# A change to a kernel

A Trainium2 kernel in Tile for eight cores. Each change is traced through the code before it is run; then its result is given, and at the end why.

## The inputs

From the reference program:

~~~python
kernel_name = 'mk_adaln_d1_jaxref_r4_593f93'
~~~

The reference program's inputs, by name, type and shape, before any split over the cores:

~~~text
L0_attn_hidden_states: bfloat16 [4, 512, 512]
L0_attn_q_w: bfloat16 [512, 512]
L0_attn_q_b: bfloat16 [512]
L0_attn_k_w: bfloat16 [512, 512]
L0_attn_k_b: bfloat16 [512]
L0_attn_v_w: bfloat16 [512, 512]
L0_attn_v_b: bfloat16 [512]
L0_attn_o_w: bfloat16 [512, 512]
L0_attn_o_b: bfloat16 [512]
L0_ffn_W1: bfloat16 [2048, 512]
L0_ffn_W2: bfloat16 [512, 2048]
L0_ffn_W3: bfloat16 [2048, 512]
L0_c: bfloat16 [4, 512]
L0_wmod: bfloat16 [512, 3072]
~~~

## The kernel

This version passes the check below.

~~~python
import ml_dtypes
import numpy as np
import concourse.bass as bass
import concourse.tile as tile
from concourse import mybir
BF = mybir.dt.bfloat16
F32 = mybir.dt.float32
ACTF = mybir.ActivationFunctionType
OP = mybir.AluOpType
P = 128
ALL = ("core_a", "core_b", "hbm")
def input_shard_spec():
    return {
        "L0_attn_hidden_states": (("core_a", "core_b"), "hbm", None),
        "L0_attn_q_w": (ALL, None),
        "L0_attn_k_w": (ALL, None),
        "L0_attn_v_w": (ALL, None),
        "L0_attn_o_w": (ALL, None),
        "L0_ffn_W1": (ALL, None),
        "L0_ffn_W2": (ALL, None),
        "L0_ffn_W3": (ALL, None),
        "L0_wmod": (None, ALL),
    }
def _hadamard(n):
    h = np.ones((1, 1))
    while h.shape[0] < n:
        h = np.block([[h, h], [h, -h]])
    return h
def _consts():
    c = np.zeros((P, 3 * P), np.float32)
    c[:, 0:P] = np.eye(P)
    c[:, P : 2 * P] = np.kron(np.eye(8), _hadamard(16))
    c[:, 2 * P : 3 * P] = _hadamard(P)
    return c.astype(ml_dtypes.bfloat16)
def kernel(tc: tile.TileContext, ins: dict, outs: list) -> None:
    nc = tc.nc
    ET = mybir.EngineType
    with tc.manual_schedule(engines={ET.PE, ET.Activation, ET.DVE, ET.Pool, ET.SP}):
        _body(tc, nc, ins, outs)
def _body(tc, nc, ins, outs):
    out = outs[0]
    x_in = ins["L0_attn_hidden_states"][:, :, :].flatten_outer_dims()
    cst_d = nc.inline_tensor(_consts(), name="cst")
    groups = [list(range(8))]
    V, S, PE = nc.vector, nc.scalar, nc.tensor
    def after(inst, dep):
        tc.add_manual_dep(
            inst.ins,
            dep.ins.name,
            mybir.DependencyInfo(mybir.DependencyClass.Sync, mybir.DependencyReason.DATA),
            reason="late load",
        )
    with tc.sbuf_pool(name="sb", bufs=1) as sb, tc.psum_pool(name="ps", bufs=1) as ps:
        def T(shape, dt, name):
            return sb.tile(shape, dt, name=name)
        def tp(shape):
            return ps.tile(shape, BF, name="tp", tag="tp", bufs=2)
        def mm(shape):
            return ps.tile(shape, F32, name="mm", tag="mm", bufs=6)
        identt = T([P, P], BF, "identt")
        cst = T([P, 2 * P], BF, "cst")
        wk = T([64, 512], BF, "wk")
        wv = T([64, 512], BF, "wv")
        wqo = T([P, 512], BF, "wqo")
        w1 = T([P, 2, 512], BF, "w1")
        w3 = T([P, 2, 512], BF, "w3")
        w2 = T([P, 8, P], BF, "w2")
        wm = T([P, 4, 384], BF, "wm")
        xt = T([P, 2, 512], BF, "xt")
        ct = T([4, 512], BF, "ct")
        qb4 = T([4, P], BF, "qb4")
        kb1 = T([1, 512], BF, "kb1")
        ob1 = T([1, 512], BF, "ob1")
        vbb = T([P, 512], BF, "vbb")
        nc.sync.dma_start(out=wk[:], in_=ins["L0_attn_k_w"][:, :])
        S.dma_start(out=ct[:], in_=ins["L0_c"][:, :])
        nc.sync.dma_start(out=wm[:], in_=ins["L0_wmod"][:, :].rearrange("(k p) c -> p k c", p=P))
        S.dma_start(out=identt[:], in_=cst_d[:, 0:P])
        nc.sync.dma_start(out=xt[:], in_=x_in.rearrange("(t p) d -> p t d", p=P))
        nc.sync.dma_start(out=wv[:], in_=ins["L0_attn_v_w"][:, :])
        nc.sync.dma_start(out=wqo[0:64, :], in_=ins["L0_attn_q_w"][:, :])
        nc.sync.dma_start(out=wqo[64:128, :], in_=ins["L0_attn_o_w"][:, :])
        nc.sync.dma_start(out=kb1[:], in_=ins["L0_attn_k_b"][:].rearrange("(k p) -> k p", k=1))
        nc.sync.dma_start(out=qb4[:], in_=ins["L0_attn_q_b"][:].rearrange("(k p) -> k p", p=P))
        nc.sync.dma_start(out=ob1[:], in_=ins["L0_attn_o_b"][:].rearrange("(k p) -> k p", k=1))
        ident = identt[:]
        bdh = cst[:, 0:P]
        h128 = cst[:, P : 2 * P]
        ones = T([1, P], BF, "ones")
        V.memset(ones[:], 1.0)
        tiny = T([1, 2], F32, "tiny")
        V.memset(tiny[:], 0.0)
        nhalf = T([P, 2], F32, "nhalf")
        V.memset(nhalf[:], -0.5)
        vaug = T([P, 2, 16, 33], BF, "vaug")
        V.memset(vaug[:, :, :, 32:33], 1.0)
        bd = T([P, 4, 4, 33], BF, "bd")
        V.memset(bd[:], 0.0)
        batch = V.snap(V.partition_id() // 2)
        wkT_l = T([P, 4, 64], BF, "wkT_l")
        wvT_l = T([P, 4, 64], BF, "wvT_l")
        wqoT_l = T([P, 2, 4, 64], BF, "wqoT_l")
        w13T_l = [[T([P, 4, P], BF, f"w13T_l{a}{w}") for w in range(2)] for a in range(2)]
        w2T_l = T([P, 16, 64], BF, "w2T_l")
        mod_l = T([P, 3, 4], F32, "mod_l")
        kv_l = T([P, 4, 33], BF, "kv_l")
        ych = [(0, 0, 512), (1, 0, 256), (1, 256, 512)]
        y_l = [T([P, hi - lo], BF, f"y_l{c}") for c, (t, lo, hi) in enumerate(ych)]
        wkT = T([P, 8, 4, 64], BF, "wkT")
        wvT = T([P, 8, 4, 64], BF, "wvT")
        wqT = T([P, 4, 8, 64], BF, "wqT")
        woT = T([P, 8, 4, 64], BF, "woT")
        w13T = [[T([P, 8, 4, P], BF, f"w13T{a}{w}") for w in range(2)] for a in range(2)]
        w2T = T([P, 8, 16, 64], BF, "w2T")
        mod_g = T([P, 8, 3, 4], F32, "mod_g")
        kv_g = T([P, 8, 4, 33], BF, "kv_g")
        y_g = [T([P, 8, hi - lo], BF, f"y_g{c}") for c, (t, lo, hi) in enumerate(ych)]
        with tc.collective(
            replica_groups=groups,
            shared_outs=[t[:] for t in (wkT, wvT, wqT, woT, *w13T[0], *w13T[1], w2T, mod_g, kv_g, *y_g)],
            sems=14,
        ) as cc:
            sems = iter(cc.sems)
            def gather(dst, src, pat):
                s = next(sems)
                inc = cc.remote_dma_broadcast_einops(dst[:], src, remote_sem=s, repeat=pat)
                cc.wait_inc(s, inc, acquire=[dst[:]])
            def copy(eng, dst, src):
                return (V.tensor_copy if eng == 0 else S.copy)(dst, src)
            def prep4(nat, rows, dst, eng):
                pt = tp([P, 4, rows])
                for i in range(4):
                    PE.transpose(pt[:, i, :], nat[:, i * P : (i + 1) * P], ident[0:rows, 0:rows])
                src = pt[:] if len(dst.shape) == 3 else pt[:].rearrange("p a (w c) -> p w a c", w=2)
                return copy(eng, dst, src)
            prep4(wk, 64, wkT_l[:], 0)
            gather(wkT, wkT_l[:], "R p a b -> S p R a b")
            sc = T([4, 512], BF, "sc")
            S.activation(sc[:], ct[:], ACTF.Silu)
            S.activation(tiny[:, 1:2], tiny[:, 0:1], ACTF.Exp)
            scT = T([P, 4, 4], BF, "scT")
            pt = tp([P, 4, 4])
            for k in range(4):
                PE.transpose(pt[:, k, :], sc[:, k * P : (k + 1) * P], ident[0:4, 0:4])
            early = copy(0, scT[:], pt[:])
            pm = mm([P, 3, 4])
            for j in range(3):
                for k in range(4):
                    PE.matmul(pm[:, j, :], wm[:, k, j * P : (j + 1) * P], scT[:, k, :], start=(k == 0), stop=(k == 3))
            copy(1, mod_l[:], pm[:])
            gather(mod_g, mod_l[:], "R p a b -> S p R a b")
            d = nc.sync.dma_start(out=w1[:], in_=ins["L0_ffn_W1"][:, :].rearrange("(a p) i -> p a i", p=P))
            after(d, early)
            prep4(wv, 64, wvT_l[:], 1)
            st1 = T([P, 2, 6], F32, "st1")
            mv1 = T([P, 2, 2], F32, "mv1")
            rs1 = T([P, 2], F32, "rs1")
            n1 = T([P, 2, 512], BF, "n1")
            def ln_stat(src, t, st, mv, rs):
                V.bn_stats(st[:, t, :], src)
                V.bn_aggr(mv[:, t, :], st[:, t, :])
                V.tensor_scalar(rs[:, t : t + 1], mv[:, t, 1:2], 1e-5, None, OP.add)
                nc.gpsimd.tensor_tensor(rs[:, t : t + 1], rs[:, t : t + 1], nhalf[:, t : t + 1], OP.pow)
            def ln_apply(src, dst, t, mv, rs):
                V.tensor_scalar(dst[:, t, :], src, mv[:, t, 0:1], rs[:, t : t + 1], OP.subtract, OP.mult)
            for t in range(2):
                ln_stat(xt[:, t, :], t, st1, mv1, rs1)
            gather(wvT, wvT_l[:], "R p a b -> S p R a b")
            for t in range(2):
                ln_apply(xt[:, t, :], n1, t, mv1, rs1)
            prep4(wqo, P, wqoT_l[:], 1)
            gather(wqT, wqoT_l[:, 0], "R p a c -> S p a R c")
            gather(woT, wqoT_l[:, 1], "R p a c -> S p R a c")
            mod = T([P, 24], F32, "mod")
            mg = mod_g[:].rearrange("p r j b -> p (r j) b")
            V.tensor_copy(mod[:], mg[:, :, bass.ds(batch, 1)].rearrange("p a b -> p (a b)"))
            modv = mod[:].rearrange("p (c i) -> p c i", c=6)
            sc1 = T([P, 2, 4], F32, "sc1")
            V.tensor_scalar(sc1[:], modv[:, 1:5:3, :], 1.0, None, OP.add)
            def make_hT(n_, t, dst, shift_c, which):
                pt = tp([P, 4, P])
                for i in range(4):
                    PE.transpose(pt[:, i, :], n_[:, t, i * P : (i + 1) * P], ident)
                last = None
                for i in range(4):
                    s, b = sc1[:, which, i : i + 1], modv[:, shift_c, i : i + 1]
                    o = dst[:, i, t * P : (t + 1) * P]
                    if i % 2 == 1:
                        last = S.activation(o, pt[:, i, :], ACTF.Identity, bias=b, scale=s)
                    else:
                        V.tensor_scalar(o, pt[:, i, :], s, b, OP.mult, OP.add)
                return last
            hT = T([P, 4, 256], BF, "hT")
            make_hT(n1, 0, hT, 0, 0)
            late = make_hT(n1, 1, hT, 0, 0)
            for dst, src in (
                (vbb[:], ins["L0_attn_v_b"][:].partition_broadcast(P)),
                (w3[:], ins["L0_ffn_W3"][:, :].rearrange("(a p) i -> p a i", p=P)),
                (cst[:], cst_d[:, P : 3 * P]),
                (w2[:], ins["L0_ffn_W2"][:, :].flatten().rearrange("(g p f) -> p g f", p=P, f=P)),
            ):
                after(nc.sync.dma_start(out=dst, in_=src), late)
            kp = T([P, 2, 512], BF, "kp")
            ke = T([P, 2, 512], BF, "ke")
            pks = []
            for t in range(2):
                pk = mm([P, 512])
                pks.append(pk)
                PE.matmul(pk[:], ones[:], kb1[:], start=True, stop=False)
                for i in range(4):
                    PE.matmul(pk[:], hT[:, i, t * P : (t + 1) * P], wkT[:, :, i, :], start=False, stop=(i == 3))
                S.activation(ke[:, t, :], pk[:], ACTF.Relu, scale=-1.0)
                S.activation(ke[:, t, :], ke[:, t, :], ACTF.Exp, scale=-1.0)
            for t in range(2):
                pv = mm([P, 512])
                for i in range(4):
                    PE.matmul(pv[:], hT[:, i, t * P : (t + 1) * P], wvT[:, :, i, :], start=(i == 0), stop=(i == 3))
                V.scalar_tensor_tensor(kp[:, t, :], pks[t][:], 1.0, ke[:, t, :], OP.add, OP.max)
                V.tensor_tensor(vaug[:, t, :, 0:32], pv[:].rearrange("p (h e) -> p h e", e=32), vbb[:].rearrange("p (h e) -> p h e", e=32), OP.add)
            qbc = T([P, 2, 4], F32, "qbc")
            pt = tp([P, 4])
            PE.transpose(pt[:], qb4[:], ident[0:4, 0:4])
            V.tensor_scalar(qbc[:, 0, :], pt[:], -1.0, None, OP.mult)
            V.tensor_scalar(qbc[:, 1, :], pt[:], 1.0, None, OP.add)
            qpT = T([P, 4, 256], BF, "qpT")
            qe = T([P, 4, 256], BF, "qe")
            pqs = {}
            def q_mm(m):
                pq = pqs[m] = mm([P, 256])
                for i in range(4):
                    PE.matmul(pq[:], wqT[:, i, 2 * m : 2 * m + 2, :].rearrange("p r c -> p (r c)"), hT[:, i, :], start=(i == 0), stop=(i == 3))
            def q_evac(m):
                pq = pqs[m]
                S.activation(qe[:, m, :], pq[:], ACTF.Relu, bias=qbc[:, 0, m : m + 1], scale=-1.0)
                S.activation(qe[:, m, :], qe[:, m, :], ACTF.Exp, scale=-1.0)
                V.scalar_tensor_tensor(qpT[:, m, :], pq[:], qbc[:, 1, m : m + 1], qe[:, m, :], OP.add, OP.max)
            q_mm(0)
            q_mm(1)
            pkv = [mm([P, 2, 132]) for _ in range(2)]
            for g in range(4):
                for t in range(2):
                    PE.matmul(pkv[g // 2][:, g % 2, :], kp[:, t, g * P : (g + 1) * P], vaug[:, t, 4 * g : 4 * g + 4, :], start=(t == 0), stop=(t == 1))
            for j in range(4):
                sl = slice(32 * j, 32 * j + 32)
                for hf in range(2):
                    copy(hf, kv_l[sl, 2 * hf : 2 * hf + 2, :], pkv[hf][sl, :, 33 * j : 33 * j + 33])
            gather(kv_g, kv_l[:], "R p a b -> S p R a b")
            q_mm(2)
            q_evac(0)
            q_mm(3)
            q_evac(1)
            gsel = T([P, 2, 4], F32, "gsel")
            gabs = T([P, 2, 4], F32, "gabs")
            gcol = T([P, 4, 4], BF, "gcol")
            ginv = T([P, 4], F32, "ginv")
            gm = modv[:, 2:6:3, :]
            V.tensor_scalar(gsel[:], gm, 0.0, 0.5, OP.is_ge, OP.subtract)
            V.scalar_tensor_tensor(gabs[:], gm, -1.0, gm, OP.mult, OP.max)
            V.tensor_scalar(gabs[:], gabs[:], 0.25, 2.0, OP.max, OP.mult)
            V.tensor_tensor(gcol[:, 0:2, :], gsel[:], gabs[:], OP.mult)
            V.tensor_copy(ginv[:], gcol[:, 1, :])
            V.reciprocal(ginv[:], ginv[:])
            V.tensor_copy(gcol[:, 2, :], ginv[:])
            V.tensor_tensor(gcol[:, 3, :], ginv[:], gcol[:, 2, :], OP.subtract)
            gbc = [T([P, 512], BF if n == 0 else F32, f"gbc{n}") for n in range(3)]
            def gate(n):
                pg = mm([P, 512])
                cols = (n,) if n < 2 else (2, 3)
                for i in range(4):
                    for c in cols:
                        PE.matmul(pg[:, i * P : (i + 1) * P], gcol[:, c, i : i + 1].to_broadcast([P, P]), ident, start=(c == cols[0]), stop=(c == cols[-1]))
                S.copy(gbc[n][:], pg[:])
            gate(0)
            q_evac(2)
            q_evac(3)
            S.activation(tiny[:, 1:2], tiny[:, 0:1], ACTF.Silu)
            gob = T([1, 512], BF, "gob")
            V.tensor_tensor(gob[:], gbc[0][0:1, :], ob1[:], OP.mult)
            wos = T([P, 4, 8, 64], BF, "wos")
            for a in range(2):
                for w, nat in enumerate((w1, w3)):
                    prep4(nat[:, a, :], P, w13T_l[a][w][:], 1)
                    gather(w13T[a][w], w13T_l[a][w][:], "R p a b -> S p R a b")
                    V.tensor_tensor(wos[:, 2 * a + w], woT[:, :, 2 * a + w, :], gbc[0][:].rearrange("p (r c) -> p r c", c=64), OP.mult)
            kvv = kv_g[:].rearrange("p (b s) g e -> p b s g e", s=2)
            for j in range(4):
                sl = slice(32 * j, 32 * j + 32)
                pair = [kvv[sl, bass.ds(batch, 1), s, :, :].rearrange("p b g e -> p (b g) e") for s in range(2)]
                V.tensor_tensor(bd[sl, :, j, :], pair[0], pair[1], OP.add)
            at = T([P, 2, 512], BF, "at")
            atT = T([P, 4, 256], BF, "atT")
            zr = T([P, 2, 16], F32, "zr")
            pas = []
            for t in range(2):
                for hf in range(2):
                    pa = mm([P, 8, 33])
                    pas.append(pa)
                    for g in range(2):
                        gg = 2 * hf + g
                        PE.matmul(pa[:, 4 * g : 4 * g + 4, :], qpT[:, gg, t * P : (t + 1) * P], bd[:, gg, :, :], start=True, stop=True)
            po = [mm([P, 512]) for _ in range(2)]
            for t in range(2):
                PE.matmul(po[t][:], ident, xt[:, t, :], start=True, stop=False)
                PE.matmul(po[t][:], ones[:], gob[:], start=False, stop=False)
            for t in range(2):
                pt = tp([P, 4, P])
                for hf in range(2):
                    pa = pas[2 * t + hf]
                    z = zr[:, t, 8 * hf : 8 * hf + 8]
                    V.tensor_scalar(z, pa[:, :, 32], 1e-6, None, OP.add)
                    V.reciprocal(z, z)
                    V.tensor_tensor(
                        at[:, t, 256 * hf : 256 * hf + 256].rearrange("p (h e) -> p h e", e=32),
                        pa[:, :, 0:32],
                        z.unsqueeze(2).to_broadcast([P, 8, 32]),
                        OP.mult,
                    )
                    for i in (2 * hf, 2 * hf + 1):
                        PE.transpose(pt[:, i, :], at[:, t, i * P : (i + 1) * P], ident)
                S.copy(atT[:, :, t * P : (t + 1) * P], pt[:])
                for i in range(4):
                    PE.matmul(po[t][:], atT[:, i, t * P : (t + 1) * P], wos[:, i], start=False, stop=(i == 3))
            n2 = T([P, 2, 512], BF, "n2")
            st2 = T([P, 2, 6], F32, "st2")
            mv2 = T([P, 2, 2], F32, "mv2")
            rs2 = T([P, 2], F32, "rs2")
            nm2 = T([P, 1], F32, "nm2")
            h2T = T([P, 4, 256], BF, "h2T")
            for t in range(2):
                ln_stat(po[t][:], t, st2, mv2, rs2)
            ln_apply(po[0][:], n2, 0, mv2, rs2)
            V.scalar_tensor_tensor(nm2[:], mv2[:, 1, 0:1], -1.0, rs2[:, 1:2], OP.mult, OP.mult)
            S.activation(n2[:, 1, :], po[1][:], ACTF.Identity, bias=nm2[:], scale=rs2[:, 1:2])
            u = T([P, 1024], BF, "u")
            for c in range(2):
                pu = mm([P, 512])
                for g in range(4):
                    PE.matmul(pu[:, g * P : (g + 1) * P], w2[:, 4 * c + g, :], bdh, start=True, stop=True)
                if c == 0:
                    make_hT(n2, 0, h2T, 3, 1)
                    make_hT(n2, 1, h2T, 3, 1)
                copy(c, u[:, 512 * c : 512 * c + 512], pu[:])
            gate(1)
            gate(2)
            x2g = T([P, 2, 512], BF, "x2g")
            for t in range(2):
                V.tensor_tensor(x2g[:, t, :], po[t][:], gbc[2][:], OP.mult)
            hid = T([P, 16, 256], BF, "hid")
            sl_ = [T([P, 256], BF, f"silu{i}") for i in range(3)]
            order = [(a, r) for a in range(2) for r in range(8)]
            for n, (a, r) in enumerate(order):
                j = 2 * r + a
                pu = mm([P, 2, 256])
                for w in range(2):
                    for i in range(4):
                        PE.matmul(pu[:, w, :], w13T[a][w][:, r, i, :], h2T[:, i, :], start=(i == 0), stop=(i == 3))
                s = sl_[n % 3]
                S.activation(s[:], pu[:, 0, :], ACTF.Silu)
                V.tensor_tensor(hid[:, j, :], s[:], pu[:, 1, :], OP.mult)
                if n < 2:
                    c = n
                    pw = mm([P, 32, 16])
                    PE.matmul(pw[:], h128, u[:, 512 * c : 512 * c + 512], start=True, stop=True)
                    o = w2T_l[:].rearrange("p h d -> p d h")[:, 32 * c : 32 * c + 32, :]
                    S.mul(o, pw[:], 2048.0 ** -0.5)
                if n == 2:
                    gather(w2T, w2T_l[:], "R p a b -> S p R a b")
            acc = [mm([P, 512]) for _ in range(2)]
            for c, (t, lo, hi) in enumerate(ych):
                PE.matmul(acc[t][:, lo:hi], ident, x2g[:, t, lo:hi], start=True, stop=False)
                for n, (a, r) in enumerate(order):
                    j = 2 * r + a
                    PE.matmul(acc[t][:, lo:hi], hid[:, j, t * P : (t + 1) * P], w2T[:, lo // 64 : hi // 64, j, :], start=False, stop=(n == 15))
                V.tensor_tensor(y_l[c][:], acc[t][:, lo:hi], gbc[1][:, lo:hi], OP.mult)
                gather(y_g[c], y_l[c][:], "R p a -> S p R a")
        ov = out[:, :, :].flatten_outer_dims().rearrange("(r t p) d -> t p r d", t=2, p=P)
        for c, (t, lo, hi) in enumerate(ych):
            nc.sync.dma_start(out=ov[t][:, :, lo:hi], in_=y_g[c][:])
~~~

## The check

Each version is built for the chip and then run in the instruction-level simulator with its race detector on. The run must end, and the outputs must be finite and agree with the reference within bounds. A version can fail by a data race, a semaphore race, a deadlock, NaN or inf, wrong values, a read of memory that it has not written, or a refusal by the build. The simulator fills memory that was never written with NaN and refuses most reads of bytes that still belong to an earlier tile. Tile gives a tile its slot at its first write; tiles of one tag take their slots in the order in which the code first writes them, while other ready work may be reordered; a deadlock over slots is found when the kernel is built. The race detector takes semaphore waits and drains, with what follows from them, as order. Queue order serves between TensorE's matmuls and transposes, except in the row-tile case below; on another engine it does not order a compute instruction's write after an earlier compute instruction's read, whatever the distance. It also counts as data races, when nothing orders them, two engines on one PSUM bank and 32-partition quadrant, reads included; two matmuls from different row tiles of one tiling mode into one bank and quadrant; and two Pool instructions in which different Q7 cores both read or both write the same 16 partitions, the cores being counted from each operand's start partition. A wait on an engine's compute instruction covers its earlier compute instructions. Most reads of SBUF or PSUM bytes last written under another tensor's name are refused, padding included.

## Change 1, to the kernel above

~~~diff
--- before.py
+++ after.py
@@ -54,9 +54,11 @@
         def T(shape, dt, name):
             return sb.tile(shape, dt, name=name)
         def tp(shape):
-            return ps.tile(shape, BF, name="tp", tag="tp", bufs=2)
+            return ps.tile(shape, BF, name="mm", tag="mm", bufs=6)
         def mm(shape):
             return ps.tile(shape, F32, name="mm", tag="mm", bufs=6)
+        def res(shape):
+            return ps.tile(shape, F32, name="res", tag="res", bufs=2)
         identt = T([P, P], BF, "identt")
         cst = T([P, 2 * P], BF, "cst")
         wk = T([64, 512], BF, "wk")
@@ -73,9 +75,9 @@
         ob1 = T([1, 512], BF, "ob1")
         vbb = T([P, 512], BF, "vbb")
         nc.sync.dma_start(out=wk[:], in_=ins["L0_attn_k_w"][:, :])
-        S.dma_start(out=ct[:], in_=ins["L0_c"][:, :])
+        S.dma_start(out=identt[:], in_=cst_d[:, 0:P])
+        nc.sync.dma_start(out=ct[:], in_=ins["L0_c"][:, :])
         nc.sync.dma_start(out=wm[:], in_=ins["L0_wmod"][:, :].rearrange("(k p) c -> p k c", p=P))
-        S.dma_start(out=identt[:], in_=cst_d[:, 0:P])
         nc.sync.dma_start(out=xt[:], in_=x_in.rearrange("(t p) d -> p t d", p=P))
         nc.sync.dma_start(out=wv[:], in_=ins["L0_attn_v_w"][:, :])
         nc.sync.dma_start(out=wqo[0:64, :], in_=ins["L0_attn_q_w"][:, :])
@@ -90,12 +92,15 @@
         V.memset(ones[:], 1.0)
         tiny = T([1, 2], F32, "tiny")
         V.memset(tiny[:], 0.0)
+        warm = T([P, 512], BF, "warm")
+        V.memset(warm[:], 0.0)
         nhalf = T([P, 2], F32, "nhalf")
         V.memset(nhalf[:], -0.5)
         vaug = T([P, 2, 16, 33], BF, "vaug")
         V.memset(vaug[:, :, :, 32:33], 1.0)
         bd = T([P, 4, 4, 33], BF, "bd")
         V.memset(bd[:], 0.0)
+        S.activation(tiny[:, 1:2], tiny[:, 0:1], ACTF.Silu)
         batch = V.snap(V.partition_id() // 2)
         wkT_l = T([P, 4, 64], BF, "wkT_l")
         wvT_l = T([P, 4, 64], BF, "wvT_l")
@@ -133,6 +138,11 @@
                     PE.transpose(pt[:, i, :], nat[:, i * P : (i + 1) * P], ident[0:rows, 0:rows])
                 src = pt[:] if len(dst.shape) == 3 else pt[:].rearrange("p a (w c) -> p w a c", w=2)
                 return copy(eng, dst, src)
+            def fill(n):
+                pf = mm([P, 512])
+                for _ in range(n):
+                    PE.matmul(pf[:], warm[:, 0:P], warm[:], start=True, stop=True)
+            fill(4)
             prep4(wk, 64, wkT_l[:], 0)
             gather(wkT, wkT_l[:], "R p a b -> S p R a b")
             sc = T([4, 512], BF, "sc")
@@ -143,14 +153,13 @@
             for k in range(4):
                 PE.transpose(pt[:, k, :], sc[:, k * P : (k + 1) * P], ident[0:4, 0:4])
             early = copy(0, scT[:], pt[:])
+            fill(2)
             pm = mm([P, 3, 4])
             for j in range(3):
                 for k in range(4):
                     PE.matmul(pm[:, j, :], wm[:, k, j * P : (j + 1) * P], scT[:, k, :], start=(k == 0), stop=(k == 3))
             copy(1, mod_l[:], pm[:])
             gather(mod_g, mod_l[:], "R p a b -> S p R a b")
-            d = nc.sync.dma_start(out=w1[:], in_=ins["L0_ffn_W1"][:, :].rearrange("(a p) i -> p a i", p=P))
-            after(d, early)
             prep4(wv, 64, wvT_l[:], 1)
             st1 = T([P, 2, 6], F32, "st1")
             mv1 = T([P, 2, 2], F32, "mv1")
@@ -162,12 +171,14 @@
                 V.tensor_scalar(rs[:, t : t + 1], mv[:, t, 1:2], 1e-5, None, OP.add)
                 nc.gpsimd.tensor_tensor(rs[:, t : t + 1], rs[:, t : t + 1], nhalf[:, t : t + 1], OP.pow)
             def ln_apply(src, dst, t, mv, rs):
-                V.tensor_scalar(dst[:, t, :], src, mv[:, t, 0:1], rs[:, t : t + 1], OP.subtract, OP.mult)
+                return V.tensor_scalar(dst[:, t, :], src, mv[:, t, 0:1], rs[:, t : t + 1], OP.subtract, OP.mult)
             for t in range(2):
                 ln_stat(xt[:, t, :], t, st1, mv1, rs1)
             gather(wvT, wvT_l[:], "R p a b -> S p R a b")
-            for t in range(2):
-                ln_apply(xt[:, t, :], n1, t, mv1, rs1)
+            early = ln_apply(xt[:, 0, :], n1, 0, mv1, rs1)
+            ln_apply(xt[:, 1, :], n1, 1, mv1, rs1)
+            d = nc.sync.dma_start(out=w1[:], in_=ins["L0_ffn_W1"][:, :].rearrange("(a p) i -> p a i", p=P))
+            after(d, early)
             prep4(wqo, P, wqoT_l[:], 1)
             gather(wqT, wqoT_l[:, 0], "R p a c -> S p a R c")
             gather(woT, wqoT_l[:, 1], "R p a c -> S p R a c")
@@ -178,21 +189,24 @@
             sc1 = T([P, 2, 4], F32, "sc1")
             V.tensor_scalar(sc1[:], modv[:, 1:5:3, :], 1.0, None, OP.add)
             def make_hT(n_, t, dst, shift_c, which):
-                pt = tp([P, 4, P])
-                for i in range(4):
-                    PE.transpose(pt[:, i, :], n_[:, t, i * P : (i + 1) * P], ident)
+                pts = [tp([P, 2 + t, P]), tp([P, 2 - t, P])]
+                for i in range(4):
+                    b_ = i >= 2 + t
+                    PE.transpose(pts[b_][:, i - b_ * (2 + t), :], n_[:, t, i * P : (i + 1) * P], ident)
                 last = None
                 for i in range(4):
                     s, b = sc1[:, which, i : i + 1], modv[:, shift_c, i : i + 1]
                     o = dst[:, i, t * P : (t + 1) * P]
-                    if i % 2 == 1:
-                        last = S.activation(o, pt[:, i, :], ACTF.Identity, bias=b, scale=s)
+                    if i >= 2 + t:
+                        last = S.activation(o, pts[1][:, i - 2 - t, :], ACTF.Identity, bias=b, scale=s)
                     else:
-                        V.tensor_scalar(o, pt[:, i, :], s, b, OP.mult, OP.add)
+                        V.tensor_scalar(o, pts[0][:, i, :], s, b, OP.mult, OP.add)
                 return last
+            fill(4)
             hT = T([P, 4, 256], BF, "hT")
             make_hT(n1, 0, hT, 0, 0)
             late = make_hT(n1, 1, hT, 0, 0)
+            fill(1)
             for dst, src in (
                 (vbb[:], ins["L0_attn_v_b"][:].partition_broadcast(P)),
                 (w3[:], ins["L0_ffn_W3"][:, :].rearrange("(a p) i -> p a i", p=P)),
@@ -200,6 +214,19 @@
                 (w2[:], ins["L0_ffn_W2"][:, :].flatten().rearrange("(g p f) -> p g f", p=P, f=P)),
             ):
                 after(nc.sync.dma_start(out=dst, in_=src), late)
+            gsel = T([P, 2, 4], F32, "gsel")
+            gabs = T([P, 2, 4], F32, "gabs")
+            gcol = T([P, 4, 4], BF, "gcol")
+            ginv = T([P, 4], F32, "ginv")
+            gm = modv[:, 2:6:3, :]
+            V.tensor_scalar(gsel[:], gm, 0.0, 0.5, OP.is_ge, OP.subtract)
+            V.scalar_tensor_tensor(gabs[:], gm, -1.0, gm, OP.mult, OP.max)
+            V.tensor_scalar(gabs[:], gabs[:], 0.25, 2.0, OP.max, OP.mult)
+            V.tensor_tensor(gcol[:, 0:2, :], gsel[:], gabs[:], OP.mult)
+            V.tensor_copy(ginv[:], gcol[:, 1, :])
+            V.reciprocal(ginv[:], ginv[:])
+            V.tensor_copy(gcol[:, 2, :], ginv[:])
+            V.tensor_tensor(gcol[:, 3, :], ginv[:], gcol[:, 2, :], OP.subtract)
             kp = T([P, 2, 512], BF, "kp")
             ke = T([P, 2, 512], BF, "ke")
             pks = []
@@ -217,11 +244,6 @@
                     PE.matmul(pv[:], hT[:, i, t * P : (t + 1) * P], wvT[:, :, i, :], start=(i == 0), stop=(i == 3))
                 V.scalar_tensor_tensor(kp[:, t, :], pks[t][:], 1.0, ke[:, t, :], OP.add, OP.max)
                 V.tensor_tensor(vaug[:, t, :, 0:32], pv[:].rearrange("p (h e) -> p h e", e=32), vbb[:].rearrange("p (h e) -> p h e", e=32), OP.add)
-            qbc = T([P, 2, 4], F32, "qbc")
-            pt = tp([P, 4])
-            PE.transpose(pt[:], qb4[:], ident[0:4, 0:4])
-            V.tensor_scalar(qbc[:, 0, :], pt[:], -1.0, None, OP.mult)
-            V.tensor_scalar(qbc[:, 1, :], pt[:], 1.0, None, OP.add)
             qpT = T([P, 4, 256], BF, "qpT")
             qe = T([P, 4, 256], BF, "qe")
             pqs = {}
@@ -234,6 +256,11 @@
                 S.activation(qe[:, m, :], pq[:], ACTF.Relu, bias=qbc[:, 0, m : m + 1], scale=-1.0)
                 S.activation(qe[:, m, :], qe[:, m, :], ACTF.Exp, scale=-1.0)
                 V.scalar_tensor_tensor(qpT[:, m, :], pq[:], qbc[:, 1, m : m + 1], qe[:, m, :], OP.add, OP.max)
+            qbc = T([P, 2, 4], F32, "qbc")
+            pt = tp([P, 4])
+            PE.transpose(pt[:], qb4[:], ident[0:4, 0:4])
+            V.tensor_scalar(qbc[:, 0, :], pt[:], -1.0, None, OP.mult)
+            V.tensor_scalar(qbc[:, 1, :], pt[:], 1.0, None, OP.add)
             q_mm(0)
             q_mm(1)
             pkv = [mm([P, 2, 132]) for _ in range(2)]
@@ -249,19 +276,6 @@
             q_evac(0)
             q_mm(3)
             q_evac(1)
-            gsel = T([P, 2, 4], F32, "gsel")
-            gabs = T([P, 2, 4], F32, "gabs")
-            gcol = T([P, 4, 4], BF, "gcol")
-            ginv = T([P, 4], F32, "ginv")
-            gm = modv[:, 2:6:3, :]
-            V.tensor_scalar(gsel[:], gm, 0.0, 0.5, OP.is_ge, OP.subtract)
-            V.scalar_tensor_tensor(gabs[:], gm, -1.0, gm, OP.mult, OP.max)
-            V.tensor_scalar(gabs[:], gabs[:], 0.25, 2.0, OP.max, OP.mult)
-            V.tensor_tensor(gcol[:, 0:2, :], gsel[:], gabs[:], OP.mult)
-            V.tensor_copy(ginv[:], gcol[:, 1, :])
-            V.reciprocal(ginv[:], ginv[:])
-            V.tensor_copy(gcol[:, 2, :], ginv[:])
-            V.tensor_tensor(gcol[:, 3, :], ginv[:], gcol[:, 2, :], OP.subtract)
             gbc = [T([P, 512], BF if n == 0 else F32, f"gbc{n}") for n in range(3)]
             def gate(n):
                 pg = mm([P, 512])
@@ -277,11 +291,15 @@
             gob = T([1, 512], BF, "gob")
             V.tensor_tensor(gob[:], gbc[0][0:1, :], ob1[:], OP.mult)
             wos = T([P, 4, 8, 64], BF, "wos")
+            def wos_scale(i):
+                V.tensor_tensor(wos[:, i], woT[:, :, i, :], gbc[0][:].rearrange("p (r c) -> p r c", c=64), OP.mult)
             for a in range(2):
                 for w, nat in enumerate((w1, w3)):
                     prep4(nat[:, a, :], P, w13T_l[a][w][:], 1)
                     gather(w13T[a][w], w13T_l[a][w][:], "R p a b -> S p R a b")
-                    V.tensor_tensor(wos[:, 2 * a + w], woT[:, :, 2 * a + w, :], gbc[0][:].rearrange("p (r c) -> p r c", c=64), OP.mult)
+            wos_scale(0)
+            wos_scale(1)
+            fill(2)
             kvv = kv_g[:].rearrange("p (b s) g e -> p b s g e", s=2)
             for j in range(4):
                 sl = slice(32 * j, 32 * j + 32)
@@ -298,17 +316,21 @@
                     for g in range(2):
                         gg = 2 * hf + g
                         PE.matmul(pa[:, 4 * g : 4 * g + 4, :], qpT[:, gg, t * P : (t + 1) * P], bd[:, gg, :, :], start=True, stop=True)
-            po = [mm([P, 512]) for _ in range(2)]
+            po = [res([P, 512]) for _ in range(2)]
             for t in range(2):
                 PE.matmul(po[t][:], ident, xt[:, t, :], start=True, stop=False)
                 PE.matmul(po[t][:], ones[:], gob[:], start=False, stop=False)
             for t in range(2):
                 pt = tp([P, 4, P])
+                for hf in range(2):
+                    V.tensor_scalar(zr[:, t, 8 * hf : 8 * hf + 8], pas[2 * t + hf][:, :, 32], 1e-6, None, OP.add)
+                for hf in range(2):
+                    z = zr[:, t, 8 * hf : 8 * hf + 8]
+                    V.reciprocal(z, z)
+                fill(2)
                 for hf in range(2):
                     pa = pas[2 * t + hf]
                     z = zr[:, t, 8 * hf : 8 * hf + 8]
-                    V.tensor_scalar(z, pa[:, :, 32], 1e-6, None, OP.add)
-                    V.reciprocal(z, z)
                     V.tensor_tensor(
                         at[:, t, 256 * hf : 256 * hf + 256].rearrange("p (h e) -> p h e", e=32),
                         pa[:, :, 0:32],
@@ -318,6 +340,8 @@
                     for i in (2 * hf, 2 * hf + 1):
                         PE.transpose(pt[:, i, :], at[:, t, i * P : (i + 1) * P], ident)
                 S.copy(atT[:, :, t * P : (t + 1) * P], pt[:])
+                wos_scale(2 + t)
+                fill(2)
                 for i in range(4):
                     PE.matmul(po[t][:], atT[:, i, t * P : (t + 1) * P], wos[:, i], start=False, stop=(i == 3))
             n2 = T([P, 2, 512], BF, "n2")
@@ -332,19 +356,16 @@
             V.scalar_tensor_tensor(nm2[:], mv2[:, 1, 0:1], -1.0, rs2[:, 1:2], OP.mult, OP.mult)
             S.activation(n2[:, 1, :], po[1][:], ACTF.Identity, bias=nm2[:], scale=rs2[:, 1:2])
             u = T([P, 1024], BF, "u")
+            x2g = T([P, 2, 512], BF, "x2g")
+            pus = [mm([P, 512]) for _ in range(2)]
             for c in range(2):
-                pu = mm([P, 512])
                 for g in range(4):
-                    PE.matmul(pu[:, g * P : (g + 1) * P], w2[:, 4 * c + g, :], bdh, start=True, stop=True)
-                if c == 0:
-                    make_hT(n2, 0, h2T, 3, 1)
-                    make_hT(n2, 1, h2T, 3, 1)
-                copy(c, u[:, 512 * c : 512 * c + 512], pu[:])
-            gate(1)
-            gate(2)
-            x2g = T([P, 2, 512], BF, "x2g")
-            for t in range(2):
-                V.tensor_tensor(x2g[:, t, :], po[t][:], gbc[2][:], OP.mult)
+                    PE.matmul(pus[c][:, g * P : (g + 1) * P], w2[:, 4 * c + g, :], bdh, start=True, stop=True)
+            S.copy(u[:, 0:512], pus[0][:])
+            fill(4)
+            make_hT(n2, 0, h2T, 3, 1)
+            make_hT(n2, 1, h2T, 3, 1)
+            fill(2)
             hid = T([P, 16, 256], BF, "hid")
             sl_ = [T([P, 256], BF, f"silu{i}") for i in range(3)]
             order = [(a, r) for a in range(2) for r in range(8)]
@@ -357,15 +378,22 @@
                 s = sl_[n % 3]
                 S.activation(s[:], pu[:, 0, :], ACTF.Silu)
                 V.tensor_tensor(hid[:, j, :], s[:], pu[:, 1, :], OP.mult)
-                if n < 2:
-                    c = n
+                if n == 0:
+                    S.copy(u[:, 512:1024], pus[1][:])
+                    gate(1)
+                if n == 3:
+                    gate(2)
+                if n in (4, 5):
+                    V.tensor_tensor(x2g[:, n - 4, :], po[n - 4][:], gbc[2][:], OP.mult)
+                if n in (1, 2):
+                    c = n - 1
                     pw = mm([P, 32, 16])
                     PE.matmul(pw[:], h128, u[:, 512 * c : 512 * c + 512], start=True, stop=True)
                     o = w2T_l[:].rearrange("p h d -> p d h")[:, 32 * c : 32 * c + 32, :]
                     S.mul(o, pw[:], 2048.0 ** -0.5)
-                if n == 2:
+                if n == 3:
                     gather(w2T, w2T_l[:], "R p a b -> S p R a b")
-            acc = [mm([P, 512]) for _ in range(2)]
+            acc = [res([P, 512]) for _ in range(2)]
             for c, (t, lo, hi) in enumerate(ych):
                 PE.matmul(acc[t][:, lo:hi], ident, x2g[:, t, lo:hi], start=True, stop=False)
                 for n, (a, r) in enumerate(order):
~~~

### Trace

1. Hunks, in order.
 - `tp` moves to tag `mm`, bufs=6; new `res`, bufs=2. The `tp` tag goes.
 - `identt` load moves up on the ACT queue; `ct` moves to the SP queue.
 - New `warm` [128,512] BF, zeroed; an early Silu on `tiny`.
 - `fill(n)`: one `mm` tile, n matmuls of `warm` by `warm`.
 - `w1` load moves after the first `ln_apply`, with `early` rebound to it.
 - `make_hT`: one PSUM tile becomes two, split 2/2 (t=0) and 3/1 (t=1).
 - The `gsel`..`gcol` block moves up; `qbc` moves after `q_evac` is defined.
 - `wos` scaling leaves the a/w loop: `wos_scale(0)`, `wos_scale(1)` after it, `wos_scale(2 + t)` inside the attention t loop.
 - `po` and `acc` use `res`; the `zr` work is regrouped with fills.
 - `pus` pair, `gate(1)`, `gate(2)`, `x2g`, the second `u` copy, `pw` and the `w2T` gather move into or shift within the hid loop.

2. PSUM space. Before: tp 2 + mm 6 = 8 banks. After: mm 6 + res 2 = 8. The largest tile is [128,512] F32 = 2 KiB, one bank; `tp([P,4,P])` is 128*4*2 = 1 KiB padded to a bank. SBUF grows by 1 KiB per partition for `warm`, while no other tile is new. This fits in PSUM exactly, and SBUF growth is small.

3. Does `fill` read anything unwritten? `V.memset(warm[:], 0.0)` precedes `fill(4)`, and covers both operands. Every matmul has `start=True, stop=True`, K=128, N=512, one bank. The tile has only TensorE accessors, so the slot frees after the last of them. Nothing reads `pf`.

4. Early hunks. `tiny` is zeroed by `V.memset(tiny[:], 0.0)` before the new Silu. `ct`, `identt` are still loaded before `prep4` and `sc` in code order, so Tile sees the read after the write. For `w1`, `early` is the instruction now returned by `ln_apply`, so `dep.ins.name` exists; its first reader is `prep4(nat[:, a, :]...)`, much later. All closed.

5. `make_hT`. t=0: `pts` shapes [P,2,P],[P,2,P]; i=0,1 go to pts[0] index 0,1; i=2,3 to pts[1] index 0,1. t=1: shapes [P,3,P],[P,1,P]; i=0..2 to pts[0], i=3 to pts[1] index 3-3=0. Readers use `pts[0][:, i, :]` for i<2+t and `pts[1][:, i - 2 - t, :]` otherwise, the same indices. VectorE reads one bank and ScalarE another. `late` is the i=3 activation, not None.

6. Slots of `mm` over the K/V/Q part: could six run out? pks0, pks1, pv0, pv1 reach 4 and are released by the `kp` and `vaug` ops. Then the `qbc` tile, pq0, pq1, pkv0, pkv1 (the `qbc` tile is freed by two VectorE ops that need only it), pq2 gives 5. `q_evac(0)` frees pq0 before pq3. `gate(0)` comes after the `kv_l` copies free both pkv tiles. No cycle.

7. Slots in attention. Four `pas` are held; the `fill(2)` tile is the fifth, `pt` the sixth (first written by a transpose after the fill). The second `fill(2)` needs a slot: the first fill is finished, and pas[0], pas[1] are last read by the two mults before it. `po` sits in `res`. t=1 needs less. Closed by the order of those reads.

8. Now `wos`. It is `wos = T([P, 4, 8, 64], BF, "wos")`, so slices 0..3. Writers after the change: `wos_scale(0)`, `wos_scale(1)` before the t loop; `wos_scale(2 + t)` in it. Readers: `PE.matmul(po[t][:], atT[:, i, ...], wos[:, i], ...)` for i in 0..3, in the same t body. By hand:
 - t=0: `wos_scale(2)` writes wos[:,2]; `fill(2)`; matmuls read wos[:,0], [:,1], [:,2], [:,3].
 - t=1: `wos_scale(3)` writes wos[:,3]; matmuls read all four.
 Is there any other writer of wos[:,3] before the t=0, i=3 matmul? The removed line `V.tensor_tensor(wos[:, 2 * a + w], woT[...]...)` wrote all four slices in the a/w loop; it is gone. No memset touches `wos`. The scaling count is four, but the fourth comes one trip late.

9. Could reordering save it? The dependency is tracked from code order: a later write after an earlier read is a write-after-read edge, so the VectorE write of wos[:,3] is held behind the t=0 matmul rather than put before it. So po[0]'s last accumulating matmul takes 512 columns of a slice never written, on every schedule. The bytes belong to `wos` itself in a bufs=1 pool, so they are untouched memory: the simulator's NaN fill goes into po[0], then `ln_stat(po[t][:], ...)`.

10. Remaining places. `po` in `res`: start by the identity matmul, then `gob`, then four matmuls; each has its own bank, and fills lie in other banks, so no `first_mm` clears them (the Trainium skill's PSUM page limits the clear to the bank and quadrants written). `acc` takes `res` slots after x2g at n=4,5 last reads `po`; `gate(2)` at n=3 precedes both. `pus[1]` is held until the n=0 copy; `pw` at n=1 reads u[:,0:512], at n=2 u[:,512:1024], both written; the gather at n=3 follows both `S.mul`. `gate(1)` at n=0 writes gbc[1], read at the end.

11. Gather order. The calls stay wkT, mod_g, wvT, wqT, woT, kv_g, four w13T, w2T, three y_g: 1+1+1+2+1+4+1+3 = 14, equal to `sems=14`. No semaphore is shared or dropped.

12. Weighing. The tags, slots, splits and gathers hold together. One fault is certain: the t=0 trip of the output projection reads `wos[:, 3]`, whose only write comes in trip t=1. The forecast is a read of never-written memory, first met at that matmul; NaN in po[0] and the outputs would be its sequel if the read were let through.

Verdict before the run: it reads memory that it has not written, or goes out of bounds (chance of passing: 3 in 100).

### Result

The version read memory that it had not written, or went out of bounds.

~~~text
concourse.bass_interp.WorkerFailure: Worker process crashed during simulation: 1 (exit code 1), 2 (exit code 1), 5 (exit code 1), 8 (exit code 1)
Worker 1 raised RuntimeError: Attempt to read data for sbuf tensor wos_399 (id: 76) accessed memory that's uninitialized
(The other workers' errors are in this exception's `raised`, and on stderr.)
~~~

## Trying a fix

Step 8 of the trace found it: the uninitialized tensor `wos_399` (id 76), reported by worker 1, is `wos`, whose slice 3 the t=0 projection reads before t=1 writes it. Both late scalings must precede the t=0 matmuls, and may stay deferred in that trip.

~~~diff
--- before.py
+++ after.py
@@ -341,5 +341,7 @@
                         PE.transpose(pt[:, i, :], at[:, t, i * P : (i + 1) * P], ident)
                 S.copy(atT[:, :, t * P : (t + 1) * P], pt[:])
-                wos_scale(2 + t)
+                if t == 0:
+                    wos_scale(2)
+                    wos_scale(3)
                 fill(2)
                 for i in range(4):
~~~

All four slices of `wos` are now written, once each, before the first projection matmul in code order, so Tile makes each projection matmul wait for the slice it reads. The inputs `woT` and `gbc[0]` are ready earlier, and no tile or semaphore is added. The t=1 trip only reads. What remains is a fault after this point that the stop hid, in the hid loop or in the reuse of the `res` slots; recounting those found none. Chance of passing: 90 in 100.

The patched version passed the check.

The run confirms that slice 3 was the fault and that nothing after it fails the check; the patched version was not run on a chip. The patch cures the fault: the same four scalings stand, once each, before the first projection matmul in code order. It gives up the deferral of `wos_scale(3)` to the t=1 trip, while `wos_scale(2)` keeps its place. All four could also stand before the t loop, beside `wos_scale(1)`.

## Why change 1 failed

The rule that decides the case comes from the check: a matmul's read of memory that the version has not written is refused. Before the change, the a/w loop wrote all four slices of `wos` ahead of the attention loop, so each projection matmul had its scaled block.

A chip would be harmed too: the code multiplies whatever bytes lie in that slice into `po[0]`, giving wrong values. A chip was not run.

The trace in hindsight. The forecast was right. Step 8 decided it, listing the writers and readers of `wos` by trip; step 9 closed the escape through reordering.

Step 7 holds: it counts four `pas`, the first fill and `pt` as six tiles, and notes that the first fill is finished when the second needs a slot. The fill tile has no reader and is released after its matmuls, so the second fill can use its slot, even without those of pas[0] and pas[1].

Recounted and holding: 8 banks, the `make_hT` indices, 14 gathers. Step 9 is false where it says that "the simulator's NaN fill goes into po[0]": the run stopped at the read itself, as step 12 forecast. Step 1 is wrong to list the `pus` pair among what moves into or shifts within the hid loop: its tiles and their matmuls stand before that loop, and only the copy out of `pus[1]` moves into it. The patched version keeps the slots, splits and PSUM lines that steps 5 to 7 and 10 argued for, and it passed, so the change held no second fault that the check sees.

To carry over. When writes of a tile's slices are moved into a loop that also reads the tile, list for the first trip which slices are written and which are read: here the first trip reads all four slices of `wos`, while one is written only in the second.
